# A change to a kernel

A Trainium2 kernel in raw Bass. Each change is traced through the code before it is run; then its result is given, and at the end why.

## The inputs

From the reference program:

~~~python
kernel_name = 'mk_flamingo_gated_d2_seqx_r8_8bfa4c'
~~~

The reference program's inputs, by name, type and shape:

~~~text
x: float32 [4, 256, 256]
ctx_512: float32 [4, 256, 64]
g_xattn: float32 [2]
g_ffn: float32 [2]
L0_xattn_W_k: float32 [64, 64]
L0_xattn_b_k: float32 [64]
L0_xattn_ln_gamma: float32 [256]
L0_xattn_ln_beta: float32 [256]
L0_ffn_gate_w: float32 [1024, 256]
L0_ffn_gate_b: float32 [1024]
L0_ffn_val_w: float32 [1024, 256]
L0_ffn_val_b: float32 [1024]
L0_ffn_out_w: float32 [256, 1024]
L0_ffn_out_b: float32 [256]
L1_xattn_Wq: float32 [2048, 256]
L1_xattn_w_kc_q: float32 [16, 128, 192]
L1_xattn_w_kc_kv: float32 [16, 128, 64]
L1_xattn_W_qr: float32 [16, 192, 64]
L1_xattn_W_kr: float32 [16, 64, 64]
L1_xattn_Wo: float32 [256, 2048]
L1_ffn_gating_w: float32 [256, 8]
L1_ffn_w1: float32 [8, 256, 1024]
L1_ffn_b1: float32 [8, 1024]
L1_ffn_w2: float32 [8, 1024, 256]
L1_ffn_b2: float32 [8, 256]
~~~

## The kernel

This version passes the check below. Parts that the changes do not touch are left out, as marked.

~~~python
from contextlib import ExitStack
import numpy as np
import concourse.bass as bass
from concourse import mybir
ALU = mybir.AluOpType
ACT = mybir.ActivationFunctionType
AX = mybir.AxisListType
F32 = mybir.dt.float32
F16 = mybir.dt.float16
BF16 = mybir.dt.bfloat16
U32 = mybir.dt.uint32
P = 128
B, S, D = 4, 256, 256
T = B * S
NT = T // P
TPB = S // P
KC = D // P
DC = 64
FH = 4 * D
# ... lines 20 to 32 left out
WS = 64.0
# ... lines 34 to 36 left out
def program(nc, A, out):
    ctx = ExitStack()
    with ctx:
        def sb(name, shape, dt=F32):
            return ctx.enter_context(nc.sbuf_tensor(name, shape, dt))
        def sem(name):
            return ctx.enter_context(nc.semaphore(name))
# ... lines 44 to 59 left out
        bank = [psum[:, 512 * i:512 * i + 512] for i in range(8)]
# ... lines 61 to 63 left out
        identf = sb("identf", [P, P])
        ident16 = sb("ident16", [P, P], F16)
        identb = sb("identb", [P, P], BF16)
        neg16 = sb("neg16", [P, P], F16)
        onesf = sb("onesf", [P, P])
        ctx_n = sb("ctx_n", [P, NT, DC])
# ... lines 70 to 91 left out
        kvt = [kvT0[:, i * T // 2:(i + 1) * T // 2].bitcast(F16) for i in range(2)]
        kv0_f = lp([NT * DC])
        kv0 = kv0_f.rearrange("p (a b) -> p a b", a=NT)
        kvr = [kv0_f[:, i * NT * DC // 2:(i + 1) * NT * DC // 2].bitcast(F16).rearrange("p (a b) -> p a b", a=NT)
# ... lines 96 to 106 left out
        kvdup = w0([NT * 2, DC]).rearrange("p (t j) d -> p t j d", t=NT)
        w0([6 * 256])
        outT = w0([2, S])
# ... lines 110 to 138 left out
        kcos = sb("kcos", [P, TPB, DC])
        ksin = sb("ksin", [P, TPB, DC])
# ... lines 141 to 149 left out
        wraw = [r1[:, 2048 * i:2048 * (i + 1)] for i in range(3)]
# ... lines 151 to 156 left out
        wabs = sb("wabs", [P, 3])
        gw = sb("gw", [P, 3])
# ... lines 159 to 191 left out
        gwt = sb("gwt", [P, KC, NE])
# ... lines 193 to 217 left out
        side = sb("side", [P, 1])
        ws = sb("ws", [P, NT])
        wn = sb("wn", [P, NT, TOPK])
# ... lines 221 to 228 stand in the diff
        c_dve, c_pool, c_act = sem("c_dve"), sem("c_pool"), sem("c_act")
        s_init = sem("s_init")
        v_st, g_rs = [sem(f"v_st{i}") for i in range(4)], [sem(f"g_rs{i}") for i in range(4)]
        v_u0, v_u1, v_u2, v_ob, g_xb = sem("v_u0"), sem("v_u1"), sem("v_u2"), sem("v_ob"), sem("g_xb")
        s_tanh = sem("s_tanh")
        p_kvT, a_kvT, p_kv, v_kv = sem("p_kvT"), sem("a_kvT"), sem("p_kv"), sem("v_kv")
        v_y0, p_yT0, a_yT0, p_oT, a_oT = sem("v_y0"), sem("p_yT0"), sem("a_yT0"), sem("p_oT"), sem("a_oT")
        p_sim, v_sst, g_srs, v_z, g_z, v_nm0, a_exp0 = (sem("p_sim"), sem("v_sst"), sem("g_srs"), sem("v_z"),
                                                       sem("g_z"), sem("v_nm0"), sem("a_exp0"))
        a_abs, p_abs, v_tern = sem("a_abs"), sem("p_abs"), sem("v_tern")
        v_q, p_qT, a_qT, p_gv, v_gv, a_silu = sem("v_q"), sem("p_qT"), sem("a_qT"), sem("p_gv"), sem("v_gv"), sem("a_silu")
        g_u, v_hq, p_hT, a_hT, p_fo = sem("g_u"), sem("v_hq"), sem("p_hT"), sem("a_hT"), sem("p_fo")
        v_qs2, a_rnd = sem("v_qs2"), sem("a_rnd")
        a_neg, p_set, a_hi, p_lo, a_lo, p_ks, a_ks = (sem("a_neg"), sem("p_set"), sem("a_hi"), sem("p_lo"), sem("a_lo"),
                                                     sem("p_ks"), sem("a_ks"))
        v_y2, p_yT2, a_yT2, v_yT2 = sem("v_y2"), sem("p_yT2"), sem("a_yT2"), sem("v_yT2")
        v_kr, p_kr, a_kr, v_krl = sem("v_kr"), sem("p_kr"), sem("a_kr"), sem("v_krl")
        p_qb, v_t1, v_t2, g_rope = sem("p_qb"), sem("v_t1"), sem("v_t2"), sem("g_rope")
        p_qz, a_qz, v_qz = sem("p_qz"), sem("a_qz"), sem("v_qz")
        p_sc, v_max, a_exp, p_at, a_at, v_at, p_cx = (sem("p_sc"), sem("v_max"), sem("a_exp"), sem("p_at"),
                                                     sem("a_at"), sem("v_at"), sem("p_cx"))
        v_norm, p_ct, a_ct, v_ct, p_out = sem("v_norm"), sem("p_ct"), sem("a_ct"), sem("v_ct"), sem("p_out")
        v_y3, g_row, p_yT3, a_yT3, p_lg = sem("v_y3"), sem("g_row"), sem("p_yT3"), sem("a_yT3"), sem("p_lg")
        v_el, a_el, v_oh, p_pos, v_idx, v_meta = sem("v_el"), sem("a_el"), sem("v_oh"), sem("p_pos"), sem("v_idx"), sem("v_meta")
        a_we, v_we = sem("a_we"), sem("v_we")
# ... lines 254 to 260 stand in the diff
        def unit(u):
            bk = bank[6 + u % 2]
            if u >= 3 * NG:
                return bk[:, 0:D], [n[:, u - 3 * NG, :] for n in nn]
            g, r = u // 3, u % 3
            if r < KC:
                return (bk.rearrange("p (a b) -> p a b", a=2),
                        [m[:, r, :, g * G * HALF:g * G * HALF + 2 * P] for m in m1])
# ... lines 269 to 275 stand in the diff
            g, h = n // G, n % G
            return [c for c in {2: [QT * (g + 2)], 3: [QT * (g + 2) + 1, QT * (g + 2) + 2]}.get(h, []) if c < QT * NGB]
# ... lines 278 to 283 left out
        block = ctx.enter_context(nc.Block())
        @block.sync
# ... lines 286 to 299 stand in the diff
                sp.dma_start(kcq[:, hs16, :], A["w_kc_q"].rearrange("h k n -> k h n")[:, hs16, :]).then_inc(d_m[i], 16)
            for dst, name in ((gb_b, "gate_b"), (vb_b, "val_b"), (ob_b, "out_b")):
                sp.dma_start(dst, A[name].partition_broadcast(P)).then_inc(d_gb, 16)
            sp.dma_start(woT, A["WoT"].rearrange("(h k) n -> k h n", k=P)).then_inc(d_n, 16)
            sp.dma_start(kckv, A["w_kc_kv"].rearrange("h k n -> k h n")).then_inc(d_n, 16)
            sp.wait_ge(v_tern, 3)
            sp.wait_ge(a_abs, 3)
            sp.dma_start(zl, A["ZL"].rearrange("a k n -> k a n")).then_inc(d_z, 16)
            sp.dma_start(zr, A["ZR"].rearrange("a k n -> k a n")).then_inc(d_z, 16)
            for i in range(SLOTS // (2 * CAP)):
                sp.dma_start(buf_d[2 * CAP * i:2 * CAP * (i + 1), :], A["empty"]).then_inc(d_zero, 16)
            sp.wait_ge(p_set, 3 * NG)
            sp.dma_start(cosq, A["cosq"]).then_inc(d_t, 16)
            sp.dma_start(sinq, A["sinq"]).then_inc(d_t, 16)
            sp.wait_ge(p_set, KB)
            sp.wait_ge(v_u1, NT)
            sp.wait_ge(p_ks, 2 * NG)
            sp.dma_start(b2b, A["b2"].partition_broadcast(P)).then_inc(d_b, 16)
            for j in range(2):
                sp.dma_start(b2c[j * W3:(j + 1) * W3], A["b2"][:, j * P:(j + 1) * P].partition_broadcast(W3)).then_inc(d_b, 16)
            def weights(e):
                if e >= 1:
                    sp.wait_ge(v_we, 4 * e)
                sp.dma_start(eraw[:, 0, :].rearrange("p (a b) -> p a b", a=KC),
                             A["w1"][e].rearrange("(a p) n -> p a n", p=P)).then_inc(d_e, 16)
                sp.dma_start(eraw[:, 1, :].rearrange("p (a b) -> p a b", a=MH),
                             A["w2"][e].rearrange("(a p) n -> p a n", p=P)).then_inc(d_e, 16)
            def dispatched(e):
                if e == 0:
                    sp.wait_ge(d_scat, 16 * NT * TOPK)
                elif e >= 2:
                    sp.wait_ge(p_bT, 2 * (e - 1))
                    sp.wait_ge(v_meta, e - 1)
                sp.dma_start(slots_u[:, e % 2, 0:2, :], buf_d[e * CAP:e * CAP + 2 * P, :].rearrange("(a p) c -> p a c", p=P))\
                    .then_inc(d_slot[e % 2], 16)
                sp.dma_start(slots_u[0:W3, e % 2, 2, :], buf_d[e * CAP + 2 * P:(e + 1) * CAP, :]).then_inc(d_slot[e % 2], 16)
# ... lines 336 to 339 left out
            for b in range(B):
                sp.wait_ge(v_u2, b + 1)
# ... lines 342 to 344 left out
                sp.dma_start(out_v[:, pair_of(b), :], x_sb[:, pair_of(b), :]).then_inc(d_out, 16)
# ... lines 346 to 349 left out
            sp.wait_ge(d_out, 16 * B)
            for r in range(6):
                sp.wait_ge(d_add[r], 16 * NE // 2)
        @block.gpsimd
        def _(pool):
            chain = [0]
            def link(ins):
                chain[0] += 1
                ins.then_inc(c_pool, 1)
                pool.wait_ge(c_pool, chain[0])
            nc.gpsimd.memset(onesf[:, :], 1.0).then_inc(s_init, 1)
            nc.gpsimd.memset(onesb[:, :], 1.0).then_inc(s_init, 1)
            nc.gpsimd.memset(mhalf[:, :], -0.5).then_inc(s_init, 1)
            nc.gpsimd.memset(magic[:, :], MAGIC).then_inc(s_init, 1)
            pool.wait_ge(s_init, 4)
# ... lines 365 to 367 left out
            def std(k, b):
                pool.wait_ge(v_st[k], b + 1)
                inv_std(TPB * b, TPB * b + TPB, g_rs[k], mv, vareps, rstd, 1e-5)
# ... lines 371 to 373 left out
            def scale_shift(b):
                pool.wait_ge(v_z, b + 1)
                if b == 0:
                    pool.wait_ge(d_l, 64)
# ... lines 378 to 381 left out
            def add_out_bias(b):
                pool.wait_ge(v_ob, 1)
                pool.wait_ge(v_q, TPB * (b + 1))
                xs = x_sb[:, TPB * b:TPB * b + TPB, :]
                nc.gpsimd.tensor_tensor(xs, xs, ob_b.unsqueeze(1).broadcast_to([P, TPB, D]), ALU.add).then_inc(g_xb, 1)
            for b in range(B):
                std(0, b)
            for s in range(B):
# ... lines 390 to 400 stand in the diff
                nc.gpsimd.tensor_tensor(v_sb[:, t % 2, UD:FH], v_sb[:, t % 2, UD:FH], g_sb[:, t % 2, UD:FH], ALU.mult)\
# ... lines 402 to 413 stand in the diff
                pool.wait_ge(v_t1, c + 1)
                if c >= QT:
# ... lines 416 to 418 left out
            def route_rows(b):
                for t in (TPB * b, TPB * b + 1):
                    pool.wait_ge(v_y3, t + 1)
                    link(nc.gpsimd.tensor_copy(rows[:, t, 0:D], y_sb[:, t, :]))
# ... lines 423 to 464 left out
            for e in range(NE):
                for m in range(MH):
                    n = e * MH + m
                    pool.wait_ge(v_h, n + 1)
                    nc.gpsimd.tensor_tensor(hs[1][:, m, :], hr[:, n % 2, :], hs[0][:, m, :], ALU.subtract)\
# ... lines 470 to 475 left out
        @block.scalar
        def _(act):
# ... lines 478 to 495 stand in the diff
            act.dma_start(iota8[:, :], A["iota8"]).then_inc(d_c, 16)
            act.dma_start(spare[:, :], A["spare"]).then_inc(d_c, 16)
            act.dma_start(tokid[:, :], A["tokid"]).then_inc(d_c, 16)
            act.dma_start(side[:, :], A["side"]).then_inc(d_c, 16)
            act.wait_ge(s_init, 4)
            act.wait_ge(d_g, 32)
            A_(tgx[:, :], gx[:, :], ACT.Tanh).then_inc(s_tanh, 1)
            A_(tgf[:, :], gf[:, :], ACT.Tanh).then_inc(s_tanh, 1)
            act.wait_ge(d_l, 64)
            for i in range(2):
                act.wait_ge(p_kvT, i + 1)
                A_(kvT0[0:DC, 512 * i:512 * i + 512], bank[i][0:DC, :], ACT.Identity, bias=bkc[0:DC, :])\
                    .then_inc(a_kvT, 1)
            def rows_turned(b):
                act.wait_ge(p_yT0, b + 1)
                A_(yt_f[:, :, b * S:(b + 1) * S], bank[4 + b % 2].rearrange("p (a b) -> p a b", a=KC), ACT.Copy)\
                    .then_inc(a_yT0, 1)
            def out_turned(b):
                act.wait_ge(p_oT, b + 1)
                if b >= 2:
# ... lines 516 to 522 stand in the diff
                act.wait_ge(v_nm0, b + 1)
                for t in (TPB * b, TPB * b + 1):
                    A_(y_sb[:, t, :], y_sb[:, t, :], ACT.Exp, bias=nm0[:, t:t + 1], accum_out=sum0[:, t:t + 1])\
                        .then_inc(a_exp0, 1)
            def unit_high(u):
                act.wait_ge(p_set, u + 1)
                src, dst = unit(u)
                A_(dst[0], src, ACT.Copy, scale=WS).then_inc(a_hi, 1)
            def unit_low(u):
                act.wait_ge(p_lo, u + 1)
                src, dst = unit(u)
                A_(dst[1], src, ACT.Copy, scale=WS).then_inc(a_lo, 1)
            for s in range(B + 1):
                if s < B:
# ... lines 537 to 562 stand in the diff
            def q_turned(t):
                act.wait_ge(p_qT, t + 1)
                if t >= 2:
                    act.wait_ge(p_gv, 2 * t - 2)
                A_(qT[:, t % 2, :], bank[0][:, 0:P].bitcast(BF16), ACT.Copy).then_inc(a_qT, 1)
            def yth_of(b):
                act.wait_ge(p_yT2, b + 1)
                A_(yth[:, :, b * S:(b + 1) * S], bank[Y2_BANK[b]].rearrange("p (a b) -> p a b", a=KC), ACT.Copy)\
                    .then_inc(a_yT2, 1)
            for s in range(NT + 2):
                if s == 0:
                    q_turned(0)
                if s + 1 < NT:
# ... lines 576 to 583 stand in the diff
                if s >= 2:
                    act.wait_ge(p_hT, s - 1)
                    A_(hqT[:, s % 2, :], bank[5][:, :].bitcast(BF16), ACT.Copy).then_inc(a_hT, 1)
                for u in units_at(s)[1:]:
                    unit_high(u)
# ... lines 589 to 603 stand in the diff
                if g >= 2:
                    act.wait_ge(p_sc, G * (g - 1))
                A_(qz[0][:, g % 2, :].rearrange("p (a b) -> p a b", a=2), qz_ps, ACT.Copy).then_inc(a_qz, 1)
# ... lines 607 to 616 left out
            def at_high(n):
# ... lines 618 to 620 left out
                A_(at[0][:, n % 2, :], bank[5][:, :], ACT.Copy).then_inc(a_at, 1)
            def ct_high(g):
# ... lines 623 to 625 left out
                A_(ct[0], bank[2][:, :], ACT.Copy).then_inc(a_ct, 1)
            def split_high(k):
# ... lines 628 to 631 left out
                A_(we[q // 2][0][:, e % 2, (q % 2) * EH:(q % 2 + 1) * EH],
                   eraw[:, q // 2, (q % 2) * EH:(q % 2 + 1) * EH], ACT.Copy, scale=WS).then_inc(a_we, 1)
            def route_turned(b):
# ... lines 635 to 637 left out
                A_(yt4, bank[0][:, :].rearrange("p (a b) -> p a b", a=KC), ACT.Copy).then_inc(a_yT3, 1)
            def route_exp(b):
                act.wait_ge(v_el, b + 1)
                A_(el[:, pair_of(b), :], el[:, pair_of(b), :], ACT.Exp).then_inc(a_el, 1)
# ... lines 642 to 662 left out
            def rows_high(e):
# ... lines 664 to 666 left out
                A_(bufT[:, 0, :], bank[0][:, :].bitcast(F16)[:, 0:KC * CAP], ACT.Copy).then_inc(a_bT, 1)
            rows_high(0)
            for e in range(NE):
                for m in range(MH):
# ... lines 671 to 674 left out
                    A_(hs[0][:, m, :], bank[2 + n % 3][:, 0:CAP], ACT.Relu, bias=b1w[:, n:n + 1]).then_inc(a_h, 1)
# ... lines 676 to 680 left out
        def _(dve):
            V = nc.vector
            chain = [0]
            def link(ins):
                chain[0] += 1
                ins.then_inc(c_dve, 1)
                dve.wait_ge(c_dve, chain[0])
            def normed(t, sig):
                V.tensor_scalar(y_sb[:, t, :], x_sb[:, t, :], mv[:, t, 0:1], rstd[:, t:t + 1],
                                ALU.subtract, ALU.mult).then_inc(sig, 1)
# ... lines 691 to 701 left out
            for h in range(2):
                dve.wait_ge(d_x[h], 16)
# ... lines 704 to 708 left out
            dve.wait_ge(d_l, 64)
            V.tensor_tensor(kv0, bank[2][:, :].rearrange("p (a b) -> p a b", a=NT),
# ... lines 711 to 717 stand in the diff
                    ins = V.tensor_tensor(ya[:, b, :, DC // 2:DC], xr[:, b, :, 0:DC // 2], ksin[:, :, DC // 2:DC],
                                          ALU.mult)
                link(ins)
            def context_rotated():
                for b in range(B):
                    ins = V.tensor_tensor(xr[:, b], xr[:, b], kcos[:, :, :], ALU.mult)
                link(ins)
                link(V.tensor_tensor(ctx_n[:, :, :], ctx_n[:, :, :], yb.rearrange("p (t d) -> p t d", t=NT), ALU.add))
                for j in range(2):
# ... lines 727 to 733 stand in the diff
                dst = (gtern, vtern, otern)[i].rearrange("p a b -> p (a b)")
                link(V.tensor_scalar(dst, wraw[i], nthr[:, i:i + 1], None, ALU.is_lt))
            def above(i):
                dst = (gtern, vtern, otern)[i].rearrange("p a b -> p (a b)")
# ... lines 738 to 744 stand in the diff
                for i in range(TPB):
                    ins = V.bn_aggr(mv2[:, TPB * b + i, :], stats2[:, TPB * b + i, :])
# ... lines 747 to 753 stand in the diff
                                          ALU.subtract, ALU.mult)
                ins.then_inc(v_z, 1)
            def sim_max(b):
                dve.wait_ge(g_z, b + 1)
                ts = slice(TPB * b, TPB * b + TPB)
                V.tensor_reduce(nm0[:, ts], y_sb[:, ts, :], AX.X, ALU.max, negate=True).then_inc(v_nm0, 1)
            def sim_update(b):
                dve.wait_ge(a_exp0, TPB * (b + 1))
                if b == 0:
                    dve.wait_ge(s_tanh, 2)
                ts = slice(TPB * b, TPB * b + TPB)
                link(V.reciprocal(r0[:, ts], sum0[:, ts]))
                link(V.tensor_scalar(r0[:, ts], r0[:, ts], tgx[:, 0:1], None, ALU.mult))
                for t in (TPB * b, TPB * b + 1):
                    V.scalar_tensor_tensor(x_sb[:, t, :], y_sb[:, t, :], r0[:, t:t + 1], x_sb[:, t, :],
                                           ALU.mult, ALU.add).then_inc(v_u0, 1)
            def q_stats(b):
                dve.wait_ge(v_u0, TPB * (b + 1))
                stats_of(b, v_st[1])
            def q_rows(b):
                ts = slice(TPB * b, TPB * b + TPB)
                dve.wait_ge(g_rs[1], b + 1)
                for t in (TPB * b, TPB * b + 1):
                    ins = V.tensor_scalar(y_sb[:, t, :], x_sb[:, t, :], mv[:, t, 0:1], rstd[:, t:t + 1],
                                          ALU.subtract, ALU.mult)
                link(ins)
                link(V.tensor_reduce(am[:, ts], y_sb[:, ts, :], AX.X, ALU.max, apply_absolute_value=True))
                link(V.tensor_scalar(am[:, ts], am[:, ts], 1e-5, 1 / 127.0, ALU.max, ALU.mult))
                link(V.reciprocal(qs[:, ts], am[:, ts]))
                V.tensor_scalar(sgs[:, ts], am[:, ts], gw[:, 0:1], None, ALU.mult)
                V.tensor_scalar(svs[:, ts], am[:, ts], gw[:, 1:2], None, ALU.mult)
                for t in (TPB * b, TPB * b + 1):
                    ins = V.tensor_scalar(y_sb[:, t, :], y_sb[:, t, :], qs[:, t:t + 1], MAGIC, ALU.mult, ALU.add)
# ... lines 787 to 818 stand in the diff
            V.tensor_scalar(ob_b, ob_b, tgf[:, 0:1], None, ALU.mult).then_inc(v_ob, 1)
            def evict(s, dst, first, scale, bias):
                dve.wait_ge(p_gv, 2 * s + (2 if first == 3 else 1))
                for i in range(2):
                    ins = V.scalar_tensor_tensor(dst[:, s % 2, 512 * i:512 * i + 512], bank[first + i][:, :], scale[:, s:s + 1],
                                                 bias[:, 512 * i:512 * i + 512], ALU.mult, ALU.add)
                ins.then_inc(v_gv, 1)
            def h_rows(t):
# ... lines 827 to 829 left out
                V.tensor_scalar(hq[:, t % 2, :], v_sb[:, t % 2, :], MAGIC, 127.0, ALU.subtract, ALU.min).then_inc(v_hq, 1)
# ... lines 831 to 840 left out
            def ffn_out(t):
                dve.wait_ge(p_fo, t + 1)
                dve.wait_ge(g_xb, t // TPB + 1)
                V.scalar_tensor_tensor(x_sb[:, t, :], bank[5][:, 0:D], sos[:, t:t + 1], x_sb[:, t, :], ALU.mult, ALU.add)\
                    .then_inc(v_u1, 1)
            def ytl_of(b):
# ... lines 847 to 859 stand in the diff
                dve.wait_ge(p_qb, c + 1)
                if c >= 2:
# ... lines 862 to 868 left out
            for s in range(NT + 2):
                if s < NT:
                    evict(s, g_sb, 1, sgs, gb_b)
                if s == NT + 1:
# ... lines 873 to 884 stand in the diff
                    turn(1)
# ... lines 886 to 892 stand in the diff
                if s >= 3 and s % 2 == 1:
                    dve.wait_ge(v_u1, s - 1)
# ... lines 895 to 902 stand in the diff
                hi, lo = [q[:, g % 2, :].rearrange("p (a b) -> p a b", a=2) for q in qz]
                V.tensor_tensor(lo, qz_ps, hi, ALU.subtract).then_inc(v_qz, 1)
# ... lines 905 to 910 left out
            def at_low(n):
                dve.wait_ge(a_at, n + 1)
                V.tensor_tensor(at[1][:, n % 2, :], bank[5][:, :], at[0][:, n % 2, :], ALU.subtract).then_inc(v_at, 1)
# ... lines 914 to 923 left out
            def ct_low(g):
                dve.wait_ge(a_ct, g + 1)
                V.tensor_tensor(ct[1], bank[2][:, :], ct[0], ALU.subtract).then_inc(v_ct, 1)
# ... lines 927 to 931 left out
            def split_low(k):
# ... lines 933 to 935 left out
                V.scalar_tensor_tensor(we[q // 2][1][:, e % 2, part], eraw[:, q // 2, part], WS,
                                       we[q // 2][0][:, e % 2, part], ALU.mult, ALU.subtract).then_inc(v_we, 1)
# ... lines 938 to 1043 left out
            def rows_low(e):
# ... lines 1045 to 1047 left out
                V.tensor_copy(bufT[:, 1, :], bank[1][:, :].bitcast(F16)[:, 0:KC * CAP]).then_inc(v_bT, 1)
# ... lines 1049 to 1081 left out
        def _(pe):
            M = nc.tensor.matmul
            TR = nc.tensor.transpose
            pe.wait_ge(d_k, 32)
            for i in range(2):
                M(bank[i][0:DC, :], wkT[0:DC, :], ctxT[0:DC, 512 * i:512 * i + 512], start=True, stop=True)\
                    .then_inc(p_kvT, 1)
            for t in range(NT):
# ... lines 1090 to 1096 stand in the diff
                    pe.wait_ge(a_yT0, b - 1)
                for it in range(TPB):
                    for jc in range(KC):
                        ins = TR(bank[4 + b % 2][:, jc * S + it * P:jc * S + (it + 1) * P],
                                 y_sb[:, TPB * b + it, jc * P:(jc + 1) * P], identf[:, :])
                ins.then_inc(p_yT0, 1)
            def values0(b):
                pe.wait_ge(a_yT0, b + 1)
                if b == 0:
                    pe.wait_ge(v_kv, 1)
                for jc in range(KC):
                    ins = M(bank[2][0:DC, 0:S], kv0[:, TPB * b + jc, :], yt_f[:, jc, b * S:(b + 1) * S],
                            start=(jc == 0), stop=(jc == KC - 1))
                ins.then_inc(p_oT, 1)
            def sims0(b):
# ... lines 1112 to 1121 stand in the diff
                bk = bank[6 + u % 2]
                if u % 6 == 0 and u < 3 * NG:
# ... lines 1124 to 1133 stand in the diff
                        ins = M(bk[i * DC:(i + 1) * DC, 0:D], kckv[:, h, :], woT[:, h, :], start=True, stop=False,
                                skip_group_check=True)
                elif u % 3 < KC:
                    kc = u % 3
                    for hh in range(G):
                        h = u // 3 * G + hh
                        ins = M(bk.rearrange("p (a b) -> p a b", a=2)[:, :, hh * DC:(hh + 1) * DC],
# ... lines 1141 to 1152 left out
            def unit_rest(u):
                if u == 0:
                    pe.wait_ge(a_neg, 1)
                pe.wait_ge(a_hi, u + 1)
                dst, (high, _) = unit(u)
# ... lines 1158 to 1166 stand in the diff
                if s < B:
                    turn_rows0(s)
# ... lines 1169 to 1185 stand in the diff
                if u < 2:
                    pe.wait_ge(a_lo, KB - 1 + u)
                elif u in (3, 4):
                    pe.wait_ge(v_yT2, u - 2)
                else:
                    pe.wait_ge(a_ks, {2: 2, 5: 4, 6: 5, 7: 7}[u])
                bk, g = bank[KS_BANK[u]], u // 2
                for j in range(2):
                    M(bk[:, j * DC:(j + 1) * DC], zl[:, 4 * u + j, :], zr[:, g, j * DC:(j + 1) * DC],
                      start=True, stop=True)
                for j in range(2):
                    ins = M(bk[:, P:2 * P], zl[:, 4 * u + 2 + j, :], zr[:, g, (1 + j) * P:(2 + j) * P],
                            start=(j == 0), stop=(j == 1))
                ins.then_inc(p_ks, 1)
# ... lines 1200 to 1219 left out
            def turn_h(t):
                pe.wait_ge(v_hq, t + 1)
                if t >= 1:
                    pe.wait_ge(v_u1, t)
                for j in range(FH // P):
                    ins = TR(bank[5][:, :].bitcast(BF16)[:, j * P:(j + 1) * P], hq[:, t % 2, j * P:(j + 1) * P],
                             identb[:, :])
                ins.then_inc(p_hT, 1)
# ... lines 1228 to 1243 left out
            def queries(c):
                g, t = c // QT, c % QT
                b, col = g // NG, (g % NG) * G * HALF + t * P
                if c == 0:
                    pe.wait_ge(a_qT, NT)
                    pe.wait_ge(a_lo, KB)
# ... lines 1250 to 1259 left out
                for half in range(2):
                    n = 0
                    for a, w in PASSES:
                        for kc in range(KC):
                            ins = M(tile_bank(c)[:, half * S:(half + 1) * S], m1[w][:, kc, half, col:col + P],
                                    (yth, ytl)[a][:, kc, b * S:(b + 1) * S], start=(n == 0), stop=(n == 5))
                            n += 1
                ins.then_inc(p_qb, 1)
# ... lines 1268 to 1273 stand in the diff
                if s + 1 < NT:
# ... lines 1275 to 1286 stand in the diff
                if s == 6:
                    unit_rest(KB - 1)
                for u in keys_at(s)[0:1]:
                    key_side(u)
                if s >= 2:
                    ffn_product(s - 2)
                for u in keys_at(s)[1:]:
                    key_side(u)
# ... lines 1295 to 1297 left out
            def latent(g):
# ... lines 1299 to 1314 left out
                for half in range(2):
                    z = zp[:, (g % NG) * 2 + half, :]
                    cols = slice(half * S, (half + 1) * S)
                    M(x[:, 0:S], z[0:DC, P:2 * P], rope[0:DC, 2, cols], start=False, stop=(half == 1),
                      skip_group_check=True)
                    ins = M(y[:, 0:S], z[DC:P, P:2 * P], rope[DC:P, 2, cols], start=False, stop=(half == 1),
                            skip_group_check=True)
                ins.then_inc(p_qz, 1)
            def scores(p):
                g, pair = p // 2, p % 2
# ... lines 1325 to 1332 stand in the diff
                    col = pair * S + st * P
                    for i, (a, w) in enumerate(PASSES):
                        done = st == TPB - 1 and i == 2
                        top = M(bank[3][:, st * S:(st + 1) * S], qz[a][0:DC, g % 2, col:col + P],
                                kvt[w][0:DC, b * S:(b + 1) * S], start=(i == 0), stop=(i == 2))
                        if done:
                            top.then_inc(p_sc, 1)
                        low = M(bank[4][:, st * S:(st + 1) * S], qz[a][DC:P, g % 2, col:col + P],
# ... lines 1341 to 1405 left out
            def route_count(b):
# ... lines 1407 to 1410 left out
                M(bank[0][:, 0:TPB * NE], trib[:, :], oh2[:, t0 * NE:(t0 + TPB) * NE], start=True, stop=False,
                  skip_group_check=True)
                for j in range(t0):
                    M(bank[0][:, 0:TPB * NE], onesb[:, :], oh2[:, j * NE:(j + TPB) * NE], start=False, stop=False,
                      skip_group_check=True)
                M(bank[0][:, NE:2 * NE], onesb[:, :], oh2[:, 0:NE], start=False, stop=True,
                  skip_group_check=True).then_inc(p_pos, 1)
            queries(2)
            latent(0)
            queries(3)
            turn_y2(B - 1)
            for c in range(4, 2 * QT):
# ... lines 1423 to 1508 left out
def tables():
# ... lines 1510 to 1521 left out
    kcos, ksin = [t.reshape(TPB, P, DC).transpose(1, 0, 2).astype(np.float32) for t in (kc, ks)]
# ... lines 1523 to 1571 left out
~~~

## The check

Each version is built for the chip and then run in the instruction-level simulator with its race detector on. The run must end, and the outputs must be finite and agree with the reference within bounds. A version can fail by a data race, a semaphore race, a deadlock, NaN or inf, wrong values, a read of memory that it has not written, or a refusal by the build. The simulator fills memory that was never written with NaN and refuses most reads of bytes that still belong to an earlier tile.

## Change 1, to the kernel above

~~~diff
--- before.py
+++ after.py
@@ -221,8 +221,8 @@
         buf_d = nc.dram_tensor("dispatch", (SLOTS + P, RW // 2), U32).ap()
         x_v = A["x"].rearrange("b (h p) d -> p (b h) d", p=P)
         out_v = out[0:T, :].rearrange("(t p) d -> p t d", p=P)
-        d_x, d_c, d_k, d_w, d_gb = [sem(f"d_x{i}") for i in range(2)], sem("d_c"), sem("d_k"), sem("d_w"), sem("d_gb")
-        d_g, d_l = sem("d_g"), sem("d_l")
+        d_x, d_c, d_k, d_w, d_gb = [sem(f"d_x{i}") for i in range(2)], sem("d_c"), sem("d_k"), [sem(f"d_w{i}") for i in range(3)], sem("d_gb")
+        d_g, d_l, d_i, d_r, v_thr = sem("d_g"), sem("d_l"), sem("d_i"), sem("d_r"), sem("v_thr")
         d_n, d_m, d_z, d_t = sem("d_n"), [sem(f"d_m{i}") for i in range(2)], sem("d_z"), sem("d_t")
         d_e, d_b, d_zero, d_scat, d_slot = sem("d_e"), sem("d_b"), sem("d_zero"), sem("d_scat"), [sem(f"d_slot{i}") for i in range(2)]
         d_add, d_out = [sem(f"d_add{i}") for i in range(6)], sem("d_out")
@@ -254,7 +254,8 @@
         p_bT, a_bT, v_bT = sem("p_bT"), sem("a_bT"), sem("v_bT")
         p_h, a_h, v_h, g_h, p_oe, v_oe = sem("p_h"), sem("a_h"), sem("v_h"), sem("g_h"), sem("p_oe"), sem("v_oe")
         UD = 5 * FH // 8
-        NCONST = 16 * 13
+        NCONST = 16 * 8
+        SIM_BANK = (0, 1, 3, 4)
         KB = 3 * NG + NH // 2
         KS_BANK = (6, 7, 7, 6, 7, 6, 7, 7)
         Y2_BANK = (6, 7, 6, 7)
@@ -269,7 +270,7 @@
             return (bk.rearrange("p (a b c) -> p a b c", a=KC, b=2),
                     [m[:, :, :, g * G * HALF + 2 * P:(g + 1) * G * HALF] for m in m1])
         def units_at(s):
-            return {0: (6, 7), 1: (8, 9), 2: (10, 11), 3: (12, 13), 4: (14, 15, 16), 5: (17, 18, 19)}.get(s, ())
+            return {s: (8 + 2 * s, 9 + 2 * s) for s in range(6)}.get(s, ())
         def keys_at(s):
             return {6: (0, 1), 7: (2,), 8: (3, 4), 9: (5, 6)}.get(s, ())
         def tiles_at(n):
@@ -286,14 +287,10 @@
         def _(sp):
             for h in range(2):
                 sp.dma_start(x_sb[:, 4 * h:4 * h + 4, :], x_v[:, 4 * h:4 * h + 4, :]).then_inc(d_x[h], 16)
-            sp.dma_start(wraw[0].rearrange("p (a b) -> p a b", a=KC),
-                         A["gate_wT"].rearrange("(a p) n -> p a n", p=P)).then_inc(d_w, 16)
-            sp.wait_ge(d_w, 16)
-            sp.dma_start(wraw[1].rearrange("p (a b) -> p a b", a=KC),
-                         A["val_wT"].rearrange("(a p) n -> p a n", p=P)).then_inc(d_w, 16)
-            sp.wait_ge(d_w, 32)
-            sp.dma_start(wraw[2].rearrange("p (a b) -> p a b", a=FH // P),
-                         A["out_wT"].rearrange("(a p) n -> p a n", p=P)).then_inc(d_w, 16)
+            for i, name in enumerate(("gate_wT", "val_wT", "out_wT")):
+                rows_in = KC if i < 2 else FH // P
+                sp.dma_start(wraw[i].rearrange("p (a b) -> p a b", a=rows_in),
+                             A[name].rearrange("(a p) n -> p a n", p=P)).then_inc(d_w[i], 16)
             for i in range(2):
                 hs16 = slice(i * NH // 2, (i + 1) * NH // 2)
                 sp.dma_start(wq[:, hs16, :], A["Wq"].rearrange("(h k) n -> k h n", k=P)[:, hs16, :]).then_inc(d_m[i], 16)
@@ -390,11 +387,12 @@
                 scale_std(s)
                 if s >= 1:
                     scale_shift(s - 1)
+            std(1, 0)
             scale_shift(B - 1)
-            for b in range(3):
+            for b in range(1, B):
                 std(1, b)
-                if b >= 1:
-                    add_out_bias(b - 1)
+                if b == 2:
+                    add_out_bias(0)
             def gate_value(t):
                 pool.wait_ge(a_silu, t + 1)
                 pool.wait_ge(v_gv, 2 * t + 2)
@@ -402,12 +400,12 @@
                     .then_inc(g_u, 1)
             for s in range(1, NT + 1):
                 gate_value(s - 1)
-                if s == 2:
-                    std(1, B - 1)
+                if s == 1:
+                    add_out_bias(1)
                 if s in (2, 4):
                     add_out_bias(1 + s // 2)
-                if s >= 3 and s % 2 == 1:
-                    std(2, (s - 3) // 2)
+                if s >= 4 and s % 2 == 0:
+                    std(2, (s - 4) // 2)
             pool.wait_ge(d_t, 32)
             def rotate(c):
                 pool.wait_ge(v_t2, 2 * c + 2)
@@ -478,18 +476,18 @@
             A_ = nc.scalar.activation
             act.dma_start(ctxT[0:DC, :], A["ctxT"]).then_inc(d_k, 16)
             act.dma_start(wkT[0:DC, :], A["W_kT"]).then_inc(d_k, 16)
+            act.dma_start(identf[:, :], A["identf"]).then_inc(d_i, 16)
             act.dma_start(gx[:, :], A["g_xattn"].partition_broadcast(P)).then_inc(d_g, 16)
             act.dma_start(gf[:, :], A["g_ffn"].partition_broadcast(P)).then_inc(d_g, 16)
             act.dma_start(bkc[0:DC, :], A["b_k"].rearrange("(p a) -> p a", a=1)).then_inc(d_l, 16)
             act.dma_start(bkb, A["b_k"].partition_broadcast(P)).then_inc(d_l, 16)
             act.dma_start(gab, A["ln_gamma"].partition_broadcast(P)).then_inc(d_l, 16)
             act.dma_start(beb, A["ln_beta"].partition_broadcast(P)).then_inc(d_l, 16)
-            act.dma_start(identf[:, :], A["identf"]).then_inc(d_c, 16)
-            act.dma_start(ident16[:, :], A["ident16"]).then_inc(d_c, 16)
-            act.dma_start(identb[:, :], A["identb"]).then_inc(d_c, 16)
-            act.dma_start(ctx_n[:, :, :], A["ctx"].rearrange("(t p) d -> p t d", p=P)).then_inc(d_c, 16)
-            act.dma_start(kcos[:, :, :], A["kcos"]).then_inc(d_c, 16)
-            act.dma_start(ksin[:, :, :], A["ksin"]).then_inc(d_c, 16)
+            act.dma_start(ctx_n[:, :, :], A["ctx"].rearrange("(t p) d -> p t d", p=P)).then_inc(d_r, 16)
+            act.dma_start(kcos[:, :, :], A["kcos"]).then_inc(d_r, 16)
+            act.dma_start(ksin[:, :, :], A["ksin"]).then_inc(d_r, 16)
+            act.dma_start(ident16[:, :], A["ident16"]).then_inc(d_r, 16)
+            act.dma_start(identb[:, :], A["identb"]).then_inc(d_r, 16)
             act.dma_start(b1s[:, :], A["b1T"]).then_inc(d_c, 16)
             act.dma_start(gwt[:, :, :], A["gating_w"].rearrange("(a p) n -> p a n", p=P)).then_inc(d_c, 16)
             act.dma_start(trib[:, :], A["trib"]).then_inc(d_c, 16)
@@ -516,7 +514,7 @@
                     act.wait_ge(p_sim, b - 1)
                 A_(outT[0:DC, b % 2, :], bank[2][0:DC, 0:S], ACT.Copy, scale=1 / 16.0).then_inc(a_oT, 1)
             def weight_mean(i):
-                act.wait_ge(d_w, 16 * (i + 1))
+                act.wait_ge(d_w[i], 16)
                 A_((gtern, vtern, otern)[i].rearrange("p a b -> p (a b)"), wraw[i], ACT.Abs, accum_out=wabs[:, i:i + 1])\
                     .then_inc(a_abs, 1)
             def sim_exp(b):
@@ -537,26 +535,23 @@
                     rows_turned(s)
                 if s >= 1:
                     out_turned(s - 1)
-                if s == 0:
-                    act.wait_ge(d_c, NCONST)
-                    A_(neg16[:, :], ident16[:, :], ACT.Copy, scale=-1.0 / WS).then_inc(a_neg, 1)
-                if s >= 2:
-                    sim_exp(s - 2)
-                if s < 3:
-                    weight_mean(s)
-            for u in range(6):
+                if s in (1, 3):
+                    weight_mean(s // 2)
+            weight_mean(2)
+            act.wait_ge(v_kr, 2)
+            A_(kvr[0], kvdup[:, :, 0, :], ACT.Copy).then_inc(a_kr, 1)
+            for i in range(2):
+                act.wait_ge(p_kr, i + 1)
+                A_(kvt[0][:, 512 * i:512 * i + 512], bank[2 - 2 * i][:, :], ACT.Copy).then_inc(a_kr, 1)
+            act.wait_ge(d_r, 80)
+            A_(neg16[:, :], ident16[:, :], ACT.Copy, scale=-1.0 / WS).then_inc(a_neg, 1)
+            sim_exp(0)
+            for u in range(8):
                 unit_high(u)
                 if u >= 1:
                     unit_low(u - 1)
-                if u == 1:
-                    sim_exp(B - 1)
-            act.wait_ge(v_kr, 2)
-            A_(kvr[0], kvdup[:, :, 0, :], ACT.Copy).then_inc(a_kr, 1)
-            act.wait_ge(p_kr, 1)
-            A_(kvt[0][:, 0:512], bank[6][:, :], ACT.Copy).then_inc(a_kr, 1)
-            unit_low(5)
-            act.wait_ge(p_kr, 2)
-            A_(kvt[0][:, 512:T], bank[7][:, :], ACT.Copy).then_inc(a_kr, 1)
+                if u in (1, 3, 6):
+                    sim_exp({1: 1, 3: 2, 6: 3}[u])
             def key_side(u):
                 act.wait_ge(p_ks, u + 1)
                 A_(zp[:, u, :], bank[KS_BANK[u]][:, 0:2 * P], ACT.Copy).then_inc(a_ks, 1)
@@ -576,8 +571,7 @@
                     q_turned(s + 1)
                 for u in units_at(s)[0:1]:
                     unit_high(u)
-                    if u > 6:
-                        unit_low(u - 1)
+                    unit_low(u - 1)
                 if s < NT:
                     act.wait_ge(v_gv, 2 * s + 1)
                     A_(g_sb[:, s % 2, :], g_sb[:, s % 2, :], ACT.Silu).then_inc(a_silu, 1)
@@ -589,15 +583,17 @@
                     unit_low(u - 1)
                 if s == 6:
                     unit_low(KB - 1)
-                for u in keys_at(s):
-                    key_side(u)
-                if s in (6, 7, 9):
-                    yth_of({6: 0, 7: 1, 9: 2}[s])
+                    key_side(0)
                 if 1 <= s <= NT:
                     t = s - 1
                     act.wait_ge(v_qs2, t + 1)
                     A_(v_sb[:, t % 2, :], v_sb[:, t % 2, :], ACT.Identity, bias=magic[:, :], scale=qs2[:, t:t + 1])\
                         .then_inc(a_rnd, 1)
+                for u in keys_at(s):
+                    if u > 0:
+                        key_side(u)
+                if s in (6, 7, 9):
+                    yth_of({6: 0, 7: 1, 9: 2}[s])
             key_side(2 * NG - 1)
             def qz_high(g):
                 act.wait_ge(p_qz, g + 1)
@@ -711,7 +707,7 @@
                             bkb.unsqueeze(1).broadcast_to([P, NT, DC]), ALU.add).then_inc(v_kv, 1)
             xr = ctx_n[:, :, :].rearrange("p (b i) d -> p b i d", b=B)
             def context_sines():
-                dve.wait_ge(d_c, NCONST)
+                dve.wait_ge(d_r, 80)
                 ya = yb.rearrange("p (b i d) -> p b i d", b=B, i=TPB)
                 for b in range(B):
                     V.tensor_tensor(ya[:, b, :, 0:DC // 2], xr[:, b, :, DC // 2:DC], ksin[:, :, 0:DC // 2], ALU.mult)
@@ -727,7 +723,7 @@
                     V.tensor_copy(kvdup[:, :, j, :], ctx_n[:, :, :]).then_inc(v_kr, 1)
             def thresholds():
                 dve.wait_ge(p_abs, 1)
-                link(V.tensor_scalar(gw[:, :], bank[3][:, 0:3], 1.0 / (FH * D), 1e-5, ALU.mult, ALU.max))
+                link(V.tensor_scalar(gw[:, :], bank[5][:, 0:3], 1.0 / (FH * D), 1e-5, ALU.mult, ALU.max))
                 V.tensor_scalar(thr[:, :], gw[:, :], 0.5, None, ALU.mult)
                 link(V.tensor_scalar(nthr[:, :], gw[:, :], -0.5, None, ALU.mult))
             def below(i):
@@ -738,7 +734,7 @@
                 V.scalar_tensor_tensor(dst, wraw[i], thr[:, i:i + 1], dst, ALU.is_gt, ALU.subtract).then_inc(v_tern, 1)
             def sim_stats(b):
                 dve.wait_ge(p_sim, b + 1)
-                sm = bank[b % 2].rearrange("p (a b) -> p a b", a=TPB)
+                sm = bank[SIM_BANK[b]].rearrange("p (a b) -> p a b", a=TPB)
                 for i in range(TPB):
                     ins = V.bn_stats(stats2[:, TPB * b + i, :], sm[:, i, :])
                 link(ins)
@@ -747,7 +743,7 @@
                 ins.then_inc(v_sst, 1)
             def sim_normed(b):
                 dve.wait_ge(g_srs, b + 1)
-                sm = bank[b % 2].rearrange("p (a b) -> p a b", a=TPB)
+                sm = bank[SIM_BANK[b]].rearrange("p (a b) -> p a b", a=TPB)
                 for i in range(TPB):
                     t = TPB * b + i
                     ins = V.tensor_scalar(y_sb[:, t, :], sm[:, i, :], mv2[:, t, 0:1], rstd2[:, t:t + 1],
@@ -787,32 +783,44 @@
                 link(ins)
                 for t in (TPB * b, TPB * b + 1):
                     V.tensor_scalar(q_sb[:, t, :], y_sb[:, t, :], MAGIC, 127.0, ALU.subtract, ALU.min).then_inc(v_q, 1)
-            for s in range(B):
-                sim_stats(s)
-                if s == 0:
-                    context_sines()
-                if s == 2:
-                    thresholds()
-                    below(0)
-                if s == 3:
-                    below(1)
-                sim_normed(s)
-                if s == 0:
-                    context_rotated()
-                if s >= 1:
-                    sim_max(s - 1)
-                if s >= 2:
-                    sim_update(s - 2)
-                    above(s - 2)
+            def keys_low():
+                dve.wait_ge(a_kr, 1)
+                V.tensor_tensor(kvr[1], kvdup[:, :, 0, :], kvr[0], ALU.subtract).then_inc(v_krl, 1)
+                for i in range(2):
+                    dve.wait_ge(a_kr, i + 2)
+                    V.tensor_tensor(kvt[1][:, 512 * i:512 * i + 512], bank[2 - 2 * i][:, :],
+                                    kvt[0][:, 512 * i:512 * i + 512], ALU.subtract).then_inc(v_krl, 1)
+            sim_stats(0)
+            context_sines()
+            sim_stats(1)
+            sim_normed(0)
+            context_rotated()
+            sim_normed(1)
+            sim_stats(2)
+            sim_max(0)
+            sim_normed(2)
+            sim_stats(3)
+            thresholds()
+            below(0)
+            sim_max(1)
+            sim_update(0)
             q_stats(0)
+            sim_normed(3)
+            above(0)
+            sim_max(2)
+            keys_low()
+            sim_update(1)
+            q_stats(1)
+            below(1)
+            sim_max(3)
+            q_rows(0)
+            above(1)
+            sim_update(2)
+            q_stats(2)
             below(2)
-            sim_max(B - 1)
-            sim_update(B - 2)
+            sim_update(3)
+            q_stats(3)
             above(2)
-            q_stats(1)
-            q_rows(0)
-            sim_update(B - 1)
-            q_stats(2)
             q_rows(1)
             dve.wait_ge(d_gb, 48)
             V.tensor_scalar(gwo[:, :], tgf[:, 0:1], gw[:, 2:3], None, ALU.mult)
@@ -847,13 +855,6 @@
                 dve.wait_ge(a_yT2, b + 1)
                 V.tensor_tensor(ytl[:, :, b * S:(b + 1) * S], bank[Y2_BANK[b]].rearrange("p (a b) -> p a b", a=KC),
                                 yth[:, :, b * S:(b + 1) * S], ALU.subtract).then_inc(v_yT2, 1)
-            def keys_low():
-                dve.wait_ge(a_kr, 1)
-                V.tensor_tensor(kvr[1], kvdup[:, :, 0, :], kvr[0], ALU.subtract).then_inc(v_krl, 1)
-                for i in range(2):
-                    dve.wait_ge(a_kr, i + 2)
-                    V.tensor_tensor(kvt[1][:, 512 * i:512 * i + 512], bank[6 + i][:, :],
-                                    kvt[0][:, 512 * i:512 * i + 512], ALU.subtract).then_inc(v_krl, 1)
             def turn(c):
                 if c == 0:
                     dve.wait_ge(d_t, 32)
@@ -873,12 +874,12 @@
                     turn(0)
                 if s >= 2:
                     h_rows(s - 2)
+                if s in (7, 8):
+                    ytl_of(s - 7)
                 if s < NT:
                     if s >= 2:
                         dve.wait_ge(v_hq, s - 1)
                     evict(s, v_sb, 3, svs, vb_b)
-                if s == 0:
-                    keys_low()
                 if 1 <= s <= NT:
                     peak(s - 1)
                 if s == NT + 1:
@@ -886,7 +887,6 @@
                 if s >= 2:
                     ffn_out(s - 2)
                 if s == 1:
-                    q_stats(B - 1)
                     q_rows(2)
                 if s == 3:
                     q_rows(3)
@@ -895,8 +895,6 @@
                     stats_of((s - 3) // 2, v_st[2])
                 if s >= 4 and s % 2 == 0:
                     rows_normed(2, (s - 4) // 2, v_y2)
-                if s in (7, 8):
-                    ytl_of(s - 7)
             V.tensor_scalar(tgx1[:, :], tgx[:, 1:2], 1.0 / WS, None, ALU.mult)
             def qz_low(g):
                 dve.wait_ge(a_qz, g + 1)
@@ -1090,7 +1088,7 @@
                 ins = M(bank[2][:, t * DC:(t + 1) * DC], ctxT[0:DC, t * P:(t + 1) * P], wkT[0:DC, :],
                         start=True, stop=True)
             ins.then_inc(p_kv, 1)
-            pe.wait_ge(d_c, NCONST)
+            pe.wait_ge(d_i, 16)
             def turn_rows0(b):
                 pe.wait_ge(v_y0, TPB * (b + 1))
                 if b >= 2:
@@ -1112,10 +1110,10 @@
                 pe.wait_ge(a_oT, b + 1)
                 if b == 0:
                     pe.wait_ge(a_kvT, 2)
-                if b >= 2:
-                    pe.wait_ge(v_z, b - 1)
+                if b == B - 1:
+                    pe.wait_ge(a_yT0, B - 1)
                 for it in range(TPB):
-                    ins = M(bank[b % 2][:, it * S:(it + 1) * S], outT[0:DC, b % 2, it * P:(it + 1) * P],
+                    ins = M(bank[SIM_BANK[b]][:, it * S:(it + 1) * S], outT[0:DC, b % 2, it * P:(it + 1) * P],
                             kvT0[0:DC, b * S:(b + 1) * S], start=True, stop=True)
                 ins.then_inc(p_sim, 1)
             def unit_product(u):
@@ -1124,10 +1122,8 @@
                     pe.wait_ge(d_m[u // 6], 32)
                 if u == 3 * NG:
                     pe.wait_ge(d_n, 32)
-                if 2 <= u < 6 or u >= 8:
+                if u >= 2:
                     pe.wait_ge(a_lo, u - 1)
-                if u in (6, 7):
-                    pe.wait_ge(v_krl, u - 4)
                 if u >= 3 * NG:
                     for i in range(2):
                         h = 2 * (u - 3 * NG) + i
@@ -1158,9 +1154,12 @@
                 M(dst, neg16[:, :], high, start=False, stop=True, skip_group_check=True).then_inc(p_lo, 1)
             def turn_keys(i):
                 pe.wait_ge(v_kr, 2)
-                pe.wait_ge(a_lo, 5 + i)
+                if i == 0:
+                    pe.wait_ge(a_oT, B)
+                else:
+                    pe.wait_ge(v_z, 1)
                 for j in range(4):
-                    ins = TR(bank[6 + i][:, j * P:(j + 1) * P], kvdup[:, 4 * i + j].rearrange("p a b -> p (a b)"),
+                    ins = TR(bank[2 - 2 * i][:, j * P:(j + 1) * P], kvdup[:, 4 * i + j].rearrange("p a b -> p (a b)"),
                              identf[:, :])
                 ins.then_inc(p_kr, 1)
             for s in range(B + 1):
@@ -1169,17 +1168,15 @@
                 if s >= 1:
                     values0(s - 1)
                     sims0(s - 1)
-                if s == 2:
-                    pe.wait_ge(s_init, 4)
-                    pe.wait_ge(a_abs, 3)
-                    M(bank[3][:, 0:3], onesf[:, :], wabs[:, :], start=True, stop=True).then_inc(p_abs, 1)
-            for u in range(6):
+            turn_keys(0)
+            turn_keys(1)
+            pe.wait_ge(s_init, 4)
+            pe.wait_ge(a_abs, 3)
+            M(bank[5][:, 0:3], onesf[:, :], wabs[:, :], start=True, stop=True).then_inc(p_abs, 1)
+            for u in range(8):
                 unit_product(u)
                 if u >= 1:
                     unit_rest(u - 1)
-            turn_keys(0)
-            unit_rest(5)
-            turn_keys(1)
             def key_side(u):
                 if u == 0:
                     pe.wait_ge(d_z, 32)
@@ -1268,6 +1265,8 @@
             for s in range(NT + 2):
                 if s == 0:
                     pe.wait_ge(v_z, B)
+                    pe.wait_ge(v_krl, 3)
+                    pe.wait_ge(d_r, 80)
                     turn_q(0)
                 if s < NT:
                     gate_value(s)
@@ -1275,12 +1274,11 @@
                     turn_q(s + 1)
                 for u in units_at(s)[0:1]:
                     unit_product(u)
-                    if u > 6:
-                        unit_rest(u - 1)
+                    unit_rest(u - 1)
+                if s >= 2:
+                    turn_h(s - 2)
                 if s >= NT:
                     queries(s - NT)
-                if s >= 2:
-                    turn_h(s - 2)
                 for u in units_at(s)[1:]:
                     unit_product(u)
                     unit_rest(u - 1)
@@ -1325,8 +1323,6 @@
                 b = g // NG
                 if pair == 0:
                     pe.wait_ge(v_qz, g + 1)
-                if p == 0:
-                    pe.wait_ge(v_krl, 3)
                 if p >= 1:
                     pe.wait_ge(a_exp, TPB * 2 * p)
                 for st in range(TPB):
~~~

### Trace

1. Hunks in order.
   - `d_w` becomes three semaphores; `d_i`, `d_r`, `v_thr` are new.
   - `NCONST` goes from 16*13 to 16*8; `SIM_BANK = (0, 1, 3, 4)` is new; `units_at` starts at unit 8.
   - SP loads the three `wraw` parts with no waits between them.
   - Pool reorders `std`, `scale_shift`, `add_out_bias`.
   - ACT moves `identf` to `d_i`, and `ctx_n`, `kcos`, `ksin`, `ident16`, `identb` to `d_r`. It waits on `d_w[i]`, moves the key copies forward (banks 2 and 0), and runs eight units early.
   - DVE waits on `d_r`, reads thresholds from bank 5, uses `SIM_BANK`, moves `keys_low` and `ytl_of`, and flattens its schedule.
   - PE waits on `d_i`, writes sims to `SIM_BANK`, turns keys in banks 2 and 0, puts the weight sum in bank 5, and changes the unit and `turn_h` order.

2. `d_w`. Each semaphore gets one DMA of 16, and `weight_mean(i)` waits `d_w[i]` for 16. The Trainium skill's DMA page wants one semaphore per transfer in flight, and this does that. The three `wraw` slices are disjoint (2048 columns each). Closed by `act.wait_ge(d_w[i], 16)`.

3. `d_r` and `d_i`. `d_r` receives five DMAs, 5*16 = 80, and every wait is for 80, so only the full total meets it. `d_i` receives one and PE waits 16. `neg16`, `context_sines` and `turn_q(0)` wait 80. `v_thr` is never used, which is harmless.

4. `SIM_BANK` on PE. b=0 takes bank 0, after `a_kvT` 2. b=1 takes bank 1, under the same wait. b=2 takes bank 3, which no earlier printed step uses. b=3 takes bank 4, previously written by `turn_rows0(0)` and `(2)`. Could ACT still be reading turn 2 there? `pe.wait_ge(a_yT0, B - 1)` is 3, so `rows_turned(0..2)` are complete. Bank 5 for the weight sum: turns 1 and 3 were read by `rows_turned(1)` and `(3)`. `a_abs` 3 comes from `weight_mean(2)`, later on the strict FIFO ACT queue, and `out_turned(3)` before it also follows `a_yT0` 4. No conflict.

5. Key turns. `turn_keys(0)` writes bank 2 after `a_oT` 4, so all `out_turned` reads are done; DVE's bank 2 read for `kv0` precedes `v_kv`, which PE waited. `turn_keys(1)` writes bank 0 after `v_z` 1, the end of `sim_normed(0)`. ACT writes `kvt[0]`, which aliases `kvT0`, after `p_kr` 1; that transpose follows all `sims0` matmuls on PE, which complete in program order. ACT writes `kvr[0]`, aliasing `kv0`, after `out_turned(3)` waited on the last `values0`. `turn_q(0)` needs `v_krl` 3, so bank 0 and bank 2 are free by then.

6. Does the new DVE order cycle with ACT, PE and Pool? ACT stops at `v_kr` 2, given by `context_rotated` after `sim_normed(0)`, which needs `g_srs` 1 only. `thresholds` waits `p_abs`, which needs `a_abs` 3, issued by ACT before the key copies, and both key turns, whose waits (`v_kr` 2, `a_oT` 4, `v_z` 1) are met. `sim_update(0)` needs `sim_exp(0)`, whose `nm0` came from `sim_max(0)` earlier. Pool at s=3 needs `v_sst` 4 (`sim_stats(3)`) and `v_z` 3, both before DVE's first wait on ACT. `std(1, 0)` needs `q_stats(0)`, which precedes `sim_normed(3)`. `sim_max(2)` needs `g_z` 3, already given. `keys_low` needs `a_kr` 3, before `sim_exp(0)`. No cycle.

7. Units. Early u = 0..7 end with high 7 and low 6. At s=0, PE does product 8 and rest 7; ACT does high 8 and low 7. At s=5 units 18 and 19, then rest 19 at s=6. Product 8 waits `a_lo` 7, given by low 6. The removed `v_krl` waits belonged to key turns in banks 6 and 7, which no longer happen.

8. Now the count on `d_c`. In the passing code the increments are `identf`, `ident16`, `identb`, `ctx_n`, `kcos`, `ksin`, `b1s`, `gwt`, `trib`, `iota8`, `spare`, `tokid`, `side`: thirteen, matching 16*13. The ACT block of DMAs is printed without a gap. After the change six leave `d_c`: `identf` to `d_i` and five to `d_r`. Seven remain: 7*16 = 112. `NCONST` is 128. A hidden eighth is not plausible, since in flight together with the others it would have let the old waits of 208 be met by differing subsets of fourteen.

9. Who waits on `NCONST` now? The three printed waits (ACT before `neg16`, DVE in `context_sines`, PE before `turn_rows0`) are all replaced. Readers of the remaining constants exist: `route_count` reads `trib[:, :]` on PE, and `gwt`, `iota8`, `tokid`, `spare` feed routing, mostly in left-out lines. Two cases follow. If a left-out line still waits `d_c` for `NCONST`, the semaphore stops at 112 and that engine stands for ever. If none does, the readers of `trib` and the rest have no edge to the ACT queue DMAs: the `d_r` total says nothing of later DMAs. That would be a data race.

10. Which case? The constant was kept and reset to 13 − 5, as if the five `d_r` transfers were the only departures; a value adjusted this way points to a surviving wait, for instance where the routing tables are first read. The left-out routing lines decide this and are not printed.

11. Weighing. Banks, key aliases and order all close. The count does not: 112 can never reach 128. Forecast: a hang at a remaining wait on `d_c`; second, a race on `trib` and the other constants if no such wait remains.

Verdict before the run: it deadlocks (chance of passing: 6 in 100).

### Result

The version failed with a data race.

~~~text
RaceCondition: Single-core race (core 0)
READ(gwt) without proper synchronization with prior op WRITE(gwt) that updates d_c to 32, but this READ only waited on d_c >= 0. The prior op is SDMA packets on HWDGE queue of Activation (qActDynamicHW) engines 0,1,2,3,4,5,6,7,8,9,10,11,12,13,14,15 (#15 on engine 0).
Prior Instruction I-842 : ACT DMACopy out=[dt.float32@gwt_set:[[16, 128], [8, 2], [1, 8]]] in=[dt.float32@in_gating_w_set:[[8, 128], [1024, 2], [1, 8]]] queue=qActDynamicHW mode=Copy oob_is_err=True cce_op=AluOpType.bypass single_packet=False ant_dge_precooked=True  update:S[d_c]+=16
Current Instruction I-5527 :  PE Matmult wait:S[v_t1]>=24 out=[dt.float32@psum_set:[[4096, 128], [1, 8]]] in=[dt.float32@gwt_set:[[16, 128], [1, 8]], dt.float32@se_set+16456:[[17664, 128], [1, 128]]] start_tensor_calc=True stop_tensor_calc=False tile_size=(128, 128) tile_position=(0, 0) 
~~~

## Trying a fix

Steps 8 and 9 found it. The READ of `gwt` on PE is step 9's second case: `d_c >= 0` shows no PE wait, while the copy raises `d_c` to 32. A wait needs step 8's 112; the other engines' likely readers of these constants lost their printed waits too.

~~~diff
--- before.py
+++ after.py
@@ -255,5 +255,5 @@
         p_h, a_h, v_h, g_h, p_oe, v_oe = sem("p_h"), sem("a_h"), sem("v_h"), sem("g_h"), sem("p_oe"), sem("v_oe")
         UD = 5 * FH // 8
-        NCONST = 16 * 8
+        NCONST = 16 * 7
         SIM_BANK = (0, 1, 3, 4)
         KB = 3 * NG + NH // 2
@@ -408,4 +408,5 @@
                     std(2, (s - 4) // 2)
             pool.wait_ge(d_t, 32)
+            pool.wait_ge(d_c, NCONST)
             def rotate(c):
                 pool.wait_ge(v_t2, 2 * c + 2)
@@ -545,4 +546,5 @@
                 A_(kvt[0][:, 512 * i:512 * i + 512], bank[2 - 2 * i][:, :], ACT.Copy).then_inc(a_kr, 1)
             act.wait_ge(d_r, 80)
+            act.wait_ge(d_c, NCONST)
             A_(neg16[:, :], ident16[:, :], ACT.Copy, scale=-1.0 / WS).then_inc(a_neg, 1)
             sim_exp(0)
@@ -824,4 +826,5 @@
             q_rows(1)
             dve.wait_ge(d_gb, 48)
+            dve.wait_ge(d_c, NCONST)
             V.tensor_scalar(gwo[:, :], tgf[:, 0:1], gw[:, 2:3], None, ALU.mult)
             V.tensor_scalar(ob_b, ob_b, tgf[:, 0:1], None, ALU.mult).then_inc(v_ob, 1)
@@ -1268,4 +1271,5 @@
                     pe.wait_ge(v_krl, 3)
                     pe.wait_ge(d_r, 80)
+                    pe.wait_ge(d_c, NCONST)
                     turn_q(0)
                 if s < NT:
~~~

All seven `d_c` transfers are issued before ACT's first wait, so 112 is reachable without a cycle. PE, DVE, ACT and Pool then meet the full count before their routing code. A left-out reader placed earlier, or another race later in the kernel that this one hid, remains possible. Both seem unlikely, since the run already reached a routing matmul. Chance of passing: 85 in 100.

The patched version passed the check.

The patched version passed, though it was not run on a chip. The pass confirms that 112 is reachable and that the four waits together suffice. The PE wait cures the reported read by real ordering, at the cost of holding `turn_q(0)` for constants used later. The ACT, DVE and Pool waits guess at left-out readers, and none was tested alone. "Lost their printed waits too" fits ACT and DVE only: Pool had no printed `d_c` wait.

## Why change 1 failed

The deciding rule comes from the Trainium skill's DMA page: a transfer's data is known to have landed once the semaphore that it raises has reached its full count. The 80 on `d_r` counts five other transfers. Before the change PE waited for 13*16 = 208 on `d_c` ahead of `turn_rows0`, so every later PE reader of these constants was covered. The change put a wait for 16 on `d_i` in its place, and the message shows that nothing PE waited for up to the read of `gwt` counted `d_c`.

On a chip nothing orders the pair either. The DMA is issued very early and the read comes thousands of instructions later, so stale data is possible by the rule but unlikely; not run.

The trace in hindsight. Step 10 went wrong. Step 9 had set out both cases, a surviving wait or an unordered read, and even named `gwt`. Step 10 then took the value of `NCONST` as a sign that some wait still used it: "a value adjusted this way points to a surviving wait". A constant's value is no evidence of a use.

The printed code pointed the other way. In the kernel before the change, PE, ACT and DVE each waited for the full `d_c` total near their start, so none of them needed a later wait; the change replaced all three. Counting uses of `NCONST` in the changed text gives none printed, which favours the race. Step 11 ranked the two cases in the wrong order.

The count in step 8 holds. The 128 did not cause the failure in this run; it would have mattered once a wait used it, which is why the patched version lowers it together with adding the waits.

To carry over. When a change splits one load semaphore into several and replaces its waits, list each transfer left on the old semaphore, then look for a wait for its full total that is ordered before each remaining reader, on the reader's own engine or on one that the reader's engine in turn waits for. A retained threshold constant does not show that any wait uses it.
